# Layer normalisation of the full-width user groups moved off TensorE: block transposes and banded sums on VectorE, cross-quadrant gathers on ScalarE, centring and scaling on GpSimd, with the narrow last group on the earlier path

A Trainium2 kernel in raw Bass, reviewed for correctness before it was run.

## The reference

~~~python
import numpy as np
import jax
import jax.numpy as jnp
def _softmax(x, axis=-1):
    return jax.nn.softmax(x, axis=axis)
def _gelu(x):
    return jax.nn.gelu(x, approximate=True)
def _silu(x):
    return jax.nn.silu(x)
def _sigmoid(x):
    return jax.nn.sigmoid(x)
def _layernorm(x, axis=-1, eps=1e-05):
    m = jnp.mean(x, axis=axis, keepdims=True)
    v = jnp.var(x, axis=axis, keepdims=True)
    return (x - m) / jnp.sqrt(v + eps)
def _scatter_add(tgt, idx, src, axis=0):
    return tgt.at[idx].add(src)
def _segment_sum(src, seg, n):
    return jax.ops.segment_sum(src, seg, n)
kernel_name = 'mk_adj_resnorm_d1_adj_r2_b98219'
def setup_inputs(seed: int=0):
    np.random.seed(seed)
    _w = jnp.asarray
    def _rec_inputs():
        import jax
        import jax.numpy as jnp
        _gk = jax.random.key(seed)
        x = -8.776e-05 + 1 * jax.random.normal(jax.random.fold_in(_gk, 1), (10000, 128), jnp.float32)
        _a = jax.random.bernoulli(jax.random.fold_in(_gk, 2), 0.0016, (10000, 10000))
        _a = jnp.logical_or(_a, jnp.eye(10000, dtype=bool))
        _af = _a.astype(jnp.float32)
        _af = _af * jax.random.uniform(jax.random.fold_in(_gk, 3), (10000, 10000), jnp.float32, 0.05, 1)
        adj = _af
        return (x, adj)
    x, adj = _rec_inputs()
    def _L0_gnn_setup():
        import jax, jax.numpy as jnp
        import numpy as np
        N_USER = 10000
        N_ITEM = 10000
        HID = 128
        key = jax.random.key(seed)
        k1, k2, k3, k4, k5, k6, k7 = jax.random.split(key, 7)
        scale = 1.0 / np.sqrt(HID)
        return {'user_feat': jax.random.normal(k1, (N_USER, HID), dtype=jnp.float32), 'item_feat': jax.random.normal(k2, (N_ITEM, HID), dtype=jnp.float32), 'adj': jax.random.uniform(k3, (N_USER, N_ITEM), dtype=jnp.float32), 'W_item': jax.random.uniform(k4, (HID, HID), dtype=jnp.float32, minval=-scale, maxval=scale), 'b_item': jax.random.uniform(k5, (HID,), dtype=jnp.float32, minval=-scale, maxval=scale), 'W_user': jax.random.uniform(k6, (HID, HID), dtype=jnp.float32, minval=-scale, maxval=scale), 'b_user': jax.random.uniform(k7, (HID,), dtype=jnp.float32, minval=-scale, maxval=scale)}
    _L0_gnn_all = _L0_gnn_setup()
    _L0_gnn_in = {k: v for k, v in _L0_gnn_all.items() if k in ('item_feat', 'W_item', 'b_item', 'W_user', 'b_user')}
    del _L0_gnn_all
    return {'x': x, 'adj': adj, 'L0_gnn_item_feat': _L0_gnn_in['item_feat'], 'L0_gnn_W_item': _L0_gnn_in['W_item'], 'L0_gnn_b_item': _L0_gnn_in['b_item'], 'L0_gnn_W_user': _L0_gnn_in['W_user'], 'L0_gnn_b_user': _L0_gnn_in['b_user']}
def reference(x, adj, L0_gnn_item_feat, L0_gnn_W_item, L0_gnn_b_item, L0_gnn_W_user, L0_gnn_b_user):
    import jax
    import jax.numpy as jnp
    def _L0_gnn_ref(user_feat, item_feat, adj, W_item, b_item, W_user, b_user):
        import jax, jax.numpy as jnp
        import numpy as np
        N_USER = 10000
        N_ITEM = 10000
        HID = 128
        h = item_feat @ W_item.T + b_item
        b = user_feat @ W_user.T + b_user
        return jax.nn.relu(adj @ h + b)
    x = _layernorm(x + _L0_gnn_ref(x, L0_gnn_item_feat, adj, L0_gnn_W_item, L0_gnn_b_item, L0_gnn_W_user, L0_gnn_b_user), axis=-1)
    return x
_drawn_inputs = setup_inputs
def setup_inputs(seed=0):
    import zlib
    import numpy as np
    out = dict(_drawn_inputs(seed))
    spreads = {}
    factors = {}
    for name, (base, spread) in spreads.items():
        noise = np.random.default_rng([zlib.crc32(name.encode()), seed]).standard_normal(out[name].shape)
        drawn = base * np.exp(spread * noise) if base else spread * noise
        out[name] = jnp.asarray(drawn.astype(out[name].dtype))
    for name, factor in factors.items():
        out[name] = (out[name] * factor).astype(out[name].dtype)
    return out
~~~

## The kernel before

This version passed the check below.

~~~python
from contextlib import ExitStack
import concourse.bass as bass
from concourse import mybir
F32 = mybir.dt.float32
F32R = mybir.dt.float32r
ALU = mybir.AluOpType
ACT = mybir.ActivationFunctionType
P = 128
N_USER = 10000
N_ITEM = 10000
HID = 128
EPS = 1e-5
WIDE = 512
NARROW = N_USER % WIDE
GROUPS = N_USER // WIDE + 1
LOOP_PAIRS = (GROUPS - 4) // 2
BLOCKS = WIDE // P
FULL = N_ITEM // P
TAIL = N_ITEM - FULL * P
USER = FULL
PER_TILE = 4
TILES = (FULL + 2) // PER_TILE
LAST = TILES - 1
LAST_FULL = FULL - LAST * PER_TILE
AT_USER, AT_FULL = 1, 2
PACK_HI, PACK_LO, PACK_HI_AGAIN = 0, 32, 64
PACKS = (PACK_HI, PACK_LO, PACK_HI_AGAIN)
HALVES = ((0, 2), (2, PER_TILE))
STEPS = TILES + 1
ADJ_RING = 5
PART_RING = 4
ITEM_RING = 4
H_RING = 4
H_PS_RING = 4
LEAD = 4
WARM = 5
RELU_AT = 4
ADD_X_AT = 5
TURN_AT = 7
STATS_AT, MOMENTS_AT = 8, 9
STD_AT = 11
RSTD_AT, SHIFT_AT = 12, 13
NORM_AT = 15
LOAD_X_AT = 10
STORE_AT = 2
def later(g, n):
    return not isinstance(g, int) or g >= n
def width(g):
    return NARROW if isinstance(g, int) and g == GROUPS - 1 else WIDE
def blocks(g):
    return -(-width(g) // P)
def adj_count(g, t):
    return g * 16 * (TILES // ADJ_RING) + 16 * (t // ADJ_RING + 1)
def steps_to(g, t):
    if t < 0:
        return steps_to(g - 1, TILES + t)
    return g * STEPS + t + 2 + (1 if t == LAST else 0)
def full_chunks(t):
    return PER_TILE if t < LAST else LAST_FULL
def chunk(t, c):
    if t < LAST:
        return t * PER_TILE + c
    return USER if c == AT_USER else t * PER_TILE + c - AT_FULL
def parts(g, t):
    steps = steps_to(g, t)
    if t == LAST:
        return [(range(AT_USER, AT_FULL), steps - 1), (range(AT_FULL, PER_TILE), steps)]
    if t == 0 and not later(g, 1):
        return [(range(*HALVES[0]), steps - 1), (range(*HALVES[1]), steps)]
    return [(range(PER_TILE), steps)]
def gnn_kernel(nc, adj_t, adj_tail, x_t, adj_narrow, tail_narrow, x_narrow, item_t, weights, out):
    with ExitStack() as ctx:
        def sb(name, shape, dt=F32):
            return ctx.enter_context(nc.sbuf_tensor(name, shape, dt))
        def psum(name, shape):
            return ctx.enter_context(nc.psum_tensor(name, shape, F32))
        def sem(name):
            return ctx.enter_context(nc.semaphore(name))
        adj = sb("adj", [P, ADJ_RING, PER_TILE, WIDE])
        adj_hi = sb("adj_hi", [P, PART_RING, PER_TILE, WIDE], F32R)
        adj_lo = sb("adj_lo", [P, PART_RING, PER_TILE, WIDE], F32R)
        tail_in = sb("tail_in", [P, WIDE])
        tail_pack = sb("tail_pack", [P, WIDE], F32R)
        xg = sb("xg", [P, WIDE])
        h_hi = sb("h_hi", [P, USER + 1, HID], F32R)
        h_lo = sb("h_lo", [P, USER + 1, HID], F32R)
        h_pack = sb("h_pack", [P, HID], F32R)
        h_full = sb("h_full", [P, H_RING, PER_TILE, HID])
        items = sb("items", [P, ITEM_RING, PER_TILE * P])
        w_all = sb("w_all", [P, 2 * HID + 2])
        bias_item = sb("bias_item", [P, HID])
        eps = sb("eps", [P, 1])
        ident = sb("ident", [P, P])
        stats = sb("stats", [P, BLOCKS, 6])
        moments = sb("moments", [P, BLOCKS, 2])
        std = sb("std", [P, BLOCKS])
        rstd = sb("rstd", [P, BLOCKS])
        shift = sb("shift", [P, BLOCKS])
        items_tail = items[:, LAST % ITEM_RING, LAST_FULL * P:LAST_FULL * P + P]
        z_t = items[:, 0, :]
        normed = items[:, 1, :].rearrange("p (b n) -> p b n", b=BLOCKS)
        w_item = w_all[:, 0:HID]
        w_user = w_all[:, HID:2 * HID]
        bias_user = w_all[:, 2 * HID:2 * HID + 1]
        b_item = w_all[:, 2 * HID + 1:2 * HID + 2]
        acc = [psum(f"acc{i}", [P, 512]) for i in range(2)]
        z_ps = psum("z_ps", [P, BLOCKS, HID])
        h_ps = [psum(f"h_ps{i}", [P, PER_TILE, HID]) for i in range(H_PS_RING)]
        bias_ps = psum("bias_ps", [P, HID])
        adj_landed = [sem(f"adj_landed{i}") for i in range(ADJ_RING)]
        half_landed = sem("half_landed")
        item_landed = [sem(f"item_landed{i}") for i in range(ITEM_RING)]
        items_tail_landed = sem("items_tail_landed")
        tail_landed = sem("tail_landed")
        x_landed = sem("x_landed")
        weights_landed = sem("weights_landed")
        out_stored = sem("out_stored")
        ident_zeroed = sem("ident_zeroed")
        ident_ready = sem("ident_ready")
        items_tail_zeroed = sem("items_tail_zeroed")
        tail_in_zeroed = sem("tail_in_zeroed")
        pads_ready = sem("pads_ready")
        bias_spread = sem("bias_spread")
        bias_ready = sem("bias_ready")
        h_product = sem("h_product")
        h_full_made = sem("h_full_made")
        w_hi_made = sem("w_hi_made")
        w_lo_made = sem("w_lo_made")
        h_hi_made = sem("h_hi_made")
        h_lo_made = sem("h_lo_made")
        h_pack_made = sem("h_pack_made")
        hi_made = sem("hi_made")
        lo_made = sem("lo_made")
        tile_done = sem("tile_done")
        relu_done = sem("relu_done")
        z_added = sem("z_added")
        z_turned = sem("z_turned")
        stats_done = sem("stats_done")
        moments_done = sem("moments_done")
        std_done = sem("std_done")
        rstd_done = sem("rstd_done")
        shift_done = sem("shift_done")
        out_ready = sem("out_ready")
        block = ctx.enter_context(nc.Block())
        @block.sync
        def _(sp):
            def load_items(t):
                if t >= ITEM_RING:
                    sp.wait_ge(h_product, t - ITEM_RING + 1)
                n = full_chunks(t) * P
                sp.dma_start(items[:, t % ITEM_RING, 0:n],
                             item_t[:, t * PER_TILE * P:t * PER_TILE * P + n]).then_inc(item_landed[t % ITEM_RING], 16)
            def load_items_tail():
                sp.wait_ge(items_tail_zeroed, 1)
                for at in PACKS:
                    sp.dma_start(items_tail[:, at:at + TAIL], item_t[:, FULL * P:N_ITEM]).then_inc(items_tail_landed, 16)
            def load_adj(g, t):
                if later(g, 1) or t >= ADJ_RING:
                    sp.wait_ge(lo_made, steps_to(g, t - ADJ_RING))
                n = full_chunks(t)
                u = width(g)
                tail_rows = adj_tail[g] if u == WIDE else tail_narrow
                full_rows = adj_t[g] if u == WIDE else adj_narrow
                if t == LAST:
                    if not later(g, 1):
                        sp.wait_ge(tail_in_zeroed, 1)
                    for at in PACKS:
                        sp.dma_start(tail_in[at:at + TAIL, 0:u], tail_rows).then_inc(tail_landed, 16)
                sp.dma_start(adj[:, t % ADJ_RING, PER_TILE - n:PER_TILE, 0:u],
                             full_rows[:, t * PER_TILE:t * PER_TILE + n, :]).then_inc(adj_landed[t % ADJ_RING], 16)
            def load_first_halves():
                for (a, b), landed in zip(HALVES, (half_landed, adj_landed[0])):
                    sp.dma_start(adj[:, 0, a:b, :], adj_t[0, :, a:b, :]).then_inc(landed, 16)
            def load_x(g):
                if later(g, 1):
                    sp.wait_ge(z_added, g)
                u = width(g)
                sp.dma_start(xg[:, 0:u], x_t[g] if u == WIDE else x_narrow).then_inc(x_landed, 16)
            def store(g):
                sp.wait_ge(out_ready, g + 1)
                n = blocks(g)
                sp.dma_start(out[g, :, 0:n, :], normed[:, 0:n, :]).then_inc(out_stored, 16)
            def load_group(g):
                for t in range(TILES):
                    if t == STORE_AT and later(g, 2):
                        store(g - 2)
                    if t == LOAD_X_AT:
                        load_x(g)
                    load_adj(g, t)
            for t in range(LEAD):
                load_items(t)
            load_first_halves()
            load_items(LEAD)
            load_adj(0, 1)
            load_items(LEAD + 1)
            for t in range(2, TILES):
                if t + LEAD < TILES:
                    load_items(t + LEAD)
                if t + LEAD == LAST:
                    load_items_tail()
                if t == LOAD_X_AT:
                    load_x(0)
                load_adj(0, t)
            load_group(1)
            with sp.Fori(1, LOOP_PAIRS + 1) as i:
                load_group(2 * i)
                load_group(2 * i + 1)
            load_group(GROUPS - 2)
            load_group(GROUPS - 1)
            store(GROUPS - 2)
            store(GROUPS - 1)
            sp.wait_ge(out_stored, 16 * GROUPS)
        @block.tensor
        def _(pe):
            def warm_up():
                pe.wait_ge(ident_ready, 1)
                for b in range(WARM):
                    nc.tensor.matmul(z_ps[:, b % BLOCKS, :], ident[:, :], ident[:, :], start=True, stop=True)
            def spread_bias():
                pe.wait_ge(weights_landed, 16)
                nc.tensor.matmul(bias_ps[:, :], b_item.to_broadcast([P, P]), ident[:, :],
                                 start=True, stop=True).then_inc(bias_spread, 1)
            def project_items(t):
                pe.wait_ge(item_landed[t % ITEM_RING], 16 * (t // ITEM_RING + 1))
                if t >= H_PS_RING:
                    pe.wait_ge(h_full_made, t - H_PS_RING + 1)
                n = full_chunks(t)
                for c in range(n):
                    mm = nc.tensor.matmul(h_ps[t % H_PS_RING][:, c, :], items[:, t % ITEM_RING, c * P:c * P + P],
                                          w_item, start=True, stop=True)
                if t == LAST:
                    pe.wait_ge(items_tail_landed, 16 * len(PACKS))
                    mm = nc.tensor.matmul(h_ps[t % H_PS_RING][:, n, :], items_tail, w_item,
                                          start=True, stop=True)
                mm.then_inc(h_product, 1)
            def tile_product(g, t, parity):
                s = t % PART_RING
                u = width(g)
                into = acc[parity][:, 0:u]
                for places, steps in parts(g, t):
                    pe.wait_ge(hi_made, steps)
                    for c in places:
                        k = chunk(t, c)
                        nc.tensor.matmul(into, h_hi[:, k, :], adj_hi[:, s, c, 0:u], start=(k == 0), stop=False)
                        nc.tensor.matmul(into, h_lo[:, k, :], adj_hi[:, s, c, 0:u], start=False, stop=False)
                    pe.wait_ge(lo_made, steps)
                    if t == LAST and AT_USER in places:
                        nc.tensor.matmul(into, h_pack[:, :], tail_pack[:, 0:u], start=False, stop=False)
                    for c in places:
                        mm = nc.tensor.matmul(into, h_hi[:, chunk(t, c), :], adj_lo[:, s, c, 0:u],
                                              start=False, stop=(t == LAST and c == PER_TILE - 1))
                mm.then_inc(tile_done, 1)
            def turn_back(g):
                pe.wait_ge(z_added, g + 1)
                if later(g, 1):
                    pe.wait_ge(out_ready, g)
                for b in range(blocks(g)):
                    mm = nc.tensor.transpose(z_ps[:, b, :], z_t[:, b * P:b * P + P], ident[:, :])
                mm.then_inc(z_turned, 1)
            def group(g, parity):
                if later(g, 2):
                    pe.wait_ge(relu_done, g - 1)
                for t in range(TILES):
                    if t == TURN_AT:
                        turn_back(g - 1)
                    tile_product(g, t, parity)
            warm_up()
            spread_bias()
            for t in range(LEAD):
                project_items(t)
            for t in range(TILES):
                if t >= 1 and t + LEAD - 1 < TILES:
                    project_items(t + LEAD - 1)
                if t == LAST:
                    pe.wait_ge(w_lo_made, 1)
                    pe.wait_ge(h_pack_made, 1)
                pe.wait_ge(h_lo_made, t + 1)
                tile_product(0, t, 0)
            pe.wait_ge(pads_ready, 1)
            group(1, 1)
            with pe.Fori(1, LOOP_PAIRS + 1) as i:
                group(2 * i, 0)
                group(2 * i + 1, 1)
            group(GROUPS - 2, 0)
            group(GROUPS - 1, 1)
            turn_back(GROUPS - 1)
        @block.scalar
        def _(act):
            def split_hi(g, t):
                a, s = t % ADJ_RING, t % PART_RING
                u = width(g)
                start = 0
                if later(g, 1) or t >= PART_RING:
                    act.wait_ge(tile_done, g * TILES + t - PART_RING + 1)
                if t == LAST:
                    act.wait_ge(tail_landed, 16 * len(PACKS) * (g + 1))
                    nc.scalar.copy(tail_pack[:, 0:u], tail_in[:, 0:u])
                    act.wait_ge(x_landed, 16 * (g + 1))
                    nc.scalar.copy(adj_hi[:, s, AT_USER, 0:u], xg[:, 0:u]).then_inc(hi_made, 1)
                    start = AT_FULL
                act.wait_ge(adj_landed[a], adj_count(g, t))
                nc.scalar.copy(adj_hi[:, s, start:, 0:u], adj[:, a, start:, 0:u]).then_inc(hi_made, 1)
            def split_hi_half(half):
                a, b = HALVES[half]
                act.wait_ge(adj_landed[0] if half else half_landed, 16)
                nc.scalar.copy(adj_hi[:, 0, a:b, :], adj[:, 0, a:b, :]).then_inc(hi_made, 1)
            def split_h(t):
                n = full_chunks(t)
                act.wait_ge(h_full_made, t + 1)
                if t == LAST:
                    nc.scalar.copy(h_pack[:, :], h_full[:, t % H_RING, n, :])
                nc.scalar.copy(h_hi[:, t * PER_TILE:t * PER_TILE + n, :],
                               h_full[:, t % H_RING, 0:n, :]).then_inc(h_hi_made, 1)
            def relu(g, parity):
                act.wait_ge(tile_done, (g + 1) * TILES)
                if later(g, 1):
                    act.wait_ge(z_turned, g)
                u = width(g)
                nc.scalar.activation(z_t[:, 0:u], acc[parity][:, 0:u], ACT.Relu,
                                     bias=bias_user).then_inc(relu_done, 1)
            def deviation(g):
                act.wait_ge(moments_done, g + 1)
                nc.scalar.activation(std[:, :], moments[:, :, 1], ACT.Sqrt, bias=eps[:, 0:1]).then_inc(std_done, 1)
            def normalise(g):
                act.wait_ge(shift_done, g + 1)
                if later(g, 1):
                    act.wait_ge(out_stored, 16 * g)
                for b in range(blocks(g)):
                    ins = nc.scalar.activation(normed[:, b, :], z_ps[:, b, :], ACT.Identity,
                                               bias=shift[:, b:b + 1], scale=rstd[:, b:b + 1])
                ins.then_inc(out_ready, 1)
            def group(g, parity):
                for t in range(TILES):
                    split_hi(g, t)
                    if t == RELU_AT:
                        relu(g - 1, 1 - parity)
                    if t == STD_AT:
                        deviation(g - 1)
                    if t == NORM_AT:
                        normalise(g - 1)
            act.dma_start(w_all[:, :], weights).then_inc(weights_landed, 16)
            for t in range(LEAD - 1):
                split_h(t)
            split_hi_half(0)
            split_hi_half(1)
            for t in range(1, TILES):
                if t == LAST:
                    act.wait_ge(weights_landed, 16)
                    nc.scalar.copy(h_hi[:, USER, :], w_user).then_inc(w_hi_made, 1)
                split_hi(0, t)
                if t + LEAD - 2 < TILES:
                    split_h(t + LEAD - 2)
            act.wait_ge(pads_ready, 1)
            group(1, 1)
            with act.Fori(1, LOOP_PAIRS + 1) as i:
                group(2 * i, 0)
                group(2 * i + 1, 1)
            group(GROUPS - 2, 0)
            group(GROUPS - 1, 1)
            relu(GROUPS - 1, 1)
            deviation(GROUPS - 1)
            normalise(GROUPS - 1)
        @block.gpsimd
        def _(pool):
            nc.gpsimd.memset(ident[:, :], 0.0).then_inc(ident_zeroed, 1)
            pool.wait_ge(ident_zeroed, 1)
            nc.gpsimd.affine_select(out=ident[:, :], in_=ident[:, :], compare_op=ALU.not_equal, fill=1.0,
                                    base=0, pattern=[[-1, P]], channel_multiplier=1).then_inc(ident_ready, 1)
            for t in range(TILES):
                n = full_chunks(t)
                k = t * PER_TILE
                if t == LAST - LEAD:
                    pool.wait_ge(h_product, LAST - ITEM_RING + 1)
                    nc.gpsimd.memset(items_tail, 0.0).then_inc(items_tail_zeroed, 1)
                pool.wait_ge(h_hi_made, t + 1)
                nc.gpsimd.tensor_tensor(h_lo[:, k:k + n, :], h_full[:, t % H_RING, 0:n, :],
                                        h_hi[:, k:k + n, :].bitcast(F32), ALU.subtract).then_inc(h_lo_made, 1)
            again = slice(PACK_HI_AGAIN, PACK_HI_AGAIN + TAIL)
            pool.wait_ge(h_lo_made, TILES)
            nc.gpsimd.tensor_tensor(h_pack[again, :], h_full[again, LAST % H_RING, LAST_FULL, :],
                                    h_pack[again, :].bitcast(F32), ALU.subtract).then_inc(h_pack_made, 1)
            pool.wait_ge(h_pack_made, 1)
            pool.wait_ge(w_hi_made, 1)
            nc.gpsimd.tensor_tensor(h_lo[:, USER, :], w_user, h_hi[:, USER, :].bitcast(F32),
                                    ALU.subtract).then_inc(w_lo_made, 1)
        @block.vector
        def _(dve):
            def add_item_bias(t):
                n = full_chunks(t) + (1 if t == LAST else 0)
                s = t % H_RING
                if t >= H_RING:
                    dve.wait_ge(h_lo_made, t - H_RING + 1)
                dve.wait_ge(h_product, t + 1)
                nc.vector.tensor_tensor(h_full[:, s, 0:n, :], h_ps[t % H_PS_RING][:, 0:n, :],
                                        bias_item[:, None, :].to_broadcast([P, n, HID]),
                                        ALU.add).then_inc(h_full_made, 1)
            def split_lo(g, t):
                a, s = t % ADJ_RING, t % PART_RING
                u = width(g)
                start = 0
                if t == LAST:
                    low = slice(PACK_LO, PACK_LO + TAIL)
                    dve.wait_ge(hi_made, steps_to(g, t) - 1)
                    nc.vector.tensor_tensor(tail_pack[low, 0:u], tail_in[low, 0:u],
                                            tail_pack[low, 0:u].bitcast(F32), ALU.subtract)
                    nc.vector.tensor_tensor(adj_lo[:, s, AT_USER, 0:u], xg[:, 0:u],
                                            adj_hi[:, s, AT_USER, 0:u].bitcast(F32),
                                            ALU.subtract).then_inc(lo_made, 1)
                    start = AT_FULL
                dve.wait_ge(hi_made, steps_to(g, t))
                nc.vector.tensor_tensor(adj_lo[:, s, start:, 0:u], adj[:, a, start:, 0:u],
                                        adj_hi[:, s, start:, 0:u].bitcast(F32), ALU.subtract).then_inc(lo_made, 1)
            def split_lo_half(half):
                a, b = HALVES[half]
                dve.wait_ge(hi_made, half + 1)
                nc.vector.tensor_tensor(adj_lo[:, 0, a:b, :], adj[:, 0, a:b, :],
                                        adj_hi[:, 0, a:b, :].bitcast(F32), ALU.subtract).then_inc(lo_made, 1)
            def add_x(g):
                dve.wait_ge(relu_done, g + 1)
                u = width(g)
                nc.vector.tensor_tensor(z_t[:, 0:u], z_t[:, 0:u], xg[:, 0:u], ALU.add).then_inc(z_added, 1)
            def statistics(g):
                dve.wait_ge(z_turned, g + 1)
                for b in range(blocks(g)):
                    ins = nc.vector.bn_stats(stats[:, b, :], z_ps[:, b, :])
                ins.then_inc(stats_done, 1)
            def aggregate(g):
                if later(g, 1):
                    dve.wait_ge(out_ready, g)
                dve.wait_ge(stats_done, g + 1)
                dve.nop(nofuse=True)
                for b in range(blocks(g)):
                    ins = nc.vector.bn_aggr(moments[:, b, :], stats[:, b, :])
                ins.then_inc(moments_done, 1)
            def reciprocal(g):
                dve.wait_ge(std_done, g + 1)
                nc.vector.reciprocal(rstd[:, :], std[:, :]).then_inc(rstd_done, 1)
            def mean_shift(g):
                dve.wait_ge(rstd_done, g + 1)
                nc.vector.scalar_tensor_tensor(out=shift[:, :], in0=moments[:, :, 0], scalar=-1.0,
                                               in1=rstd[:, :], op0=ALU.mult, op1=ALU.mult).then_inc(shift_done, 1)
            def group(g):
                for t in range(TILES):
                    split_lo(g, t)
                    if t == ADD_X_AT:
                        add_x(g - 1)
                    if t == STATS_AT:
                        statistics(g - 1)
                    if t == MOMENTS_AT:
                        aggregate(g - 1)
                    if t == RSTD_AT:
                        reciprocal(g - 1)
                    if t == SHIFT_AT:
                        mean_shift(g - 1)
            nc.vector.memset(tail_in[:, :], 0.0).then_inc(tail_in_zeroed, 1)
            nc.vector.memset(eps[:, :], EPS).then_inc(pads_ready, 1)
            dve.wait_ge(bias_spread, 1)
            nc.vector.tensor_copy(bias_item[:, :], bias_ps[:, :]).then_inc(bias_ready, 1)
            dve.wait_ge(bias_ready, 1)
            for t in range(LEAD):
                add_item_bias(t)
            split_lo_half(0)
            split_lo_half(1)
            for t in range(1, TILES):
                split_lo(0, t)
                if t + LEAD - 1 < TILES:
                    add_item_bias(t + LEAD - 1)
            group(1)
            with dve.Fori(1, LOOP_PAIRS + 1) as i:
                group(2 * i)
                group(2 * i + 1)
            group(GROUPS - 2)
            group(GROUPS - 1)
            add_x(GROUPS - 1)
            statistics(GROUPS - 1)
            aggregate(GROUPS - 1)
            reciprocal(GROUPS - 1)
            mean_shift(GROUPS - 1)
def kernel(x, adj, L0_gnn_item_feat, L0_gnn_W_item, L0_gnn_b_item, L0_gnn_W_user, L0_gnn_b_user):
    import numpy as np
    import concourse.bacc as bacc
    from concourse.bass_utils import run_bass_kernel_spmd
    full = FULL * P
    wide = N_USER - NARROW
    adj, x = np.asarray(adj), np.asarray(x)
    groups = adj[:wide].reshape(GROUPS - 1, WIDE, N_ITEM)
    arrays = {
        "adj_t": np.ascontiguousarray(groups[:, :, :full].reshape(GROUPS - 1, WIDE, FULL, P).transpose(0, 3, 2, 1)),
        "adj_tail": np.ascontiguousarray(groups[:, :, full:].transpose(0, 2, 1)),
        "x_t": np.ascontiguousarray(x[:wide].reshape(GROUPS - 1, WIDE, HID).transpose(0, 2, 1)),
        "adj_narrow": np.ascontiguousarray(adj[wide:, :full].reshape(NARROW, FULL, P).transpose(2, 1, 0)),
        "tail_narrow": np.ascontiguousarray(adj[wide:, full:].T),
        "x_narrow": np.ascontiguousarray(x[wide:].T),
        "item_t": np.ascontiguousarray(np.asarray(L0_gnn_item_feat).T),
        "weights": np.concatenate([np.asarray(L0_gnn_W_item).T, np.asarray(L0_gnn_W_user).T,
                                   np.asarray(L0_gnn_b_user)[:, None], np.asarray(L0_gnn_b_item)[:, None]], axis=1),
    }
    nc = bacc.Bacc("TRN2", target_bir_lowering=False, num_devices=1)
    args = [nc.dram_tensor(n, v.shape, mybir.dt.from_np(v.dtype), kind="ExternalInput").ap() for n, v in arrays.items()]
    out = nc.dram_tensor("out", (GROUPS, P, BLOCKS, HID), F32, kind="ExternalOutput").ap()
    gnn_kernel(nc, *args, out)
    r = run_bass_kernel_spmd(nc, [arrays], core_ids=[0])
    got = r.results[0]["out"]
    return got.transpose(0, 2, 1, 3).reshape(GROUPS * WIDE, HID)[:N_USER].copy()
~~~

## The change

The change takes the four TensorE transposes per group out of the matmul stream. For the 19 wide groups, VectorE transposes `z_t` in 32×32 blocks and sums each band of 32 features. ScalarE gathers the four quadrant sums onto partitions 0–31 and spreads the mean and reciprocal deviation back, and GpSimd centres and scales the result in place. Wide groups are stored in the block-transposed layout and reordered on the host, while the narrow group 19 keeps the PE transpose with `bn_stats` and writes to its own output `out_last`.

~~~diff
--- before.py
+++ after.py
@@ -5,8 +5,11 @@
 F32R = mybir.dt.float32r
 ALU = mybir.AluOpType
 ACT = mybir.ActivationFunctionType
 P = 128
+SQ = 32
+QUADS = P // SQ
+BANDS = 512 // SQ
 N_USER = 10000
 N_ITEM = 10000
 HID = 128
 EPS = 1e-5
@@ -35,13 +38,20 @@
 LEAD = 4
 WARM = 5
 RELU_AT = 4
 ADD_X_AT = 5
-TURN_AT = 7
-STATS_AT, MOMENTS_AT = 8, 9
-STD_AT = 11
-RSTD_AT, SHIFT_AT = 12, 13
-NORM_AT = 15
+TURN_AT = 6
+SUM_AT = 7
+GATHER_SUMS_AT = 8
+TOTAL_AT = 9
+SPREAD_MEAN_AT = 10
+SQUARE_AT = 12
+SUM_SQUARES_AT = 13
+GATHER_SQUARES_AT = 14
+TOTAL_SQUARES_AT = 15
+STD_AT = 15
+RSTD_AT = 16
+SPREAD_RSTD_AT = 17
 LOAD_X_AT = 10
 STORE_AT = 2
 def later(g, n):
     return not isinstance(g, int) or g >= n
@@ -67,9 +77,9 @@
         return [(range(AT_USER, AT_FULL), steps - 1), (range(AT_FULL, PER_TILE), steps)]
     if t == 0 and not later(g, 1):
         return [(range(*HALVES[0]), steps - 1), (range(*HALVES[1]), steps)]
     return [(range(PER_TILE), steps)]
-def gnn_kernel(nc, adj_t, adj_tail, x_t, adj_narrow, tail_narrow, x_narrow, item_t, weights, out):
+def gnn_kernel(nc, adj_t, adj_tail, x_t, adj_narrow, tail_narrow, x_narrow, item_t, weights, out, out_last):
     with ExitStack() as ctx:
         def sb(name, shape, dt=F32):
             return ctx.enter_context(nc.sbuf_tensor(name, shape, dt))
         def psum(name, shape):
@@ -90,16 +100,26 @@
         w_all = sb("w_all", [P, 2 * HID + 2])
         bias_item = sb("bias_item", [P, HID])
         eps = sb("eps", [P, 1])
         ident = sb("ident", [P, P])
+        part = sb("part", [P, BANDS])
+        gathered = sb("gathered", [SQ, QUADS, BANDS])
+        total = sb("total", [SQ, BANDS])
+        std_32 = sb("std_32", [SQ, BANDS])
+        rstd_32 = sb("rstd_32", [SQ, BANDS])
+        minus_mean = sb("minus_mean", [P, BANDS])
+        rstd_all = sb("rstd_all", [P, BANDS])
         stats = sb("stats", [P, BLOCKS, 6])
         moments = sb("moments", [P, BLOCKS, 2])
         std = sb("std", [P, BLOCKS])
         rstd = sb("rstd", [P, BLOCKS])
         shift = sb("shift", [P, BLOCKS])
         items_tail = items[:, LAST % ITEM_RING, LAST_FULL * P:LAST_FULL * P + P]
         z_t = items[:, 0, :]
-        normed = items[:, 1, :].rearrange("p (b n) -> p b n", b=BLOCKS)
+        z_b = items[:, 1, :].rearrange("p (n j) -> p n j", j=SQ)
+        normed_last = items[:, 1, :].rearrange("p (b n) -> p b n", b=BLOCKS)
+        centred = items[:, 2, :].rearrange("p (n j) -> p n j", j=SQ)
+        squares = items[:, 3, :].rearrange("p (n j) -> p n j", j=SQ)
         w_item = w_all[:, 0:HID]
         w_user = w_all[:, HID:2 * HID]
         bias_user = w_all[:, 2 * HID:2 * HID + 1]
         b_item = w_all[:, 2 * HID + 1:2 * HID + 2]
@@ -134,8 +154,17 @@
         tile_done = sem("tile_done")
         relu_done = sem("relu_done")
         z_added = sem("z_added")
         z_turned = sem("z_turned")
+        summed = sem("summed")
+        gathered_in = sem("gathered_in")
+        totalled = sem("totalled")
+        mean_spread = sem("mean_spread")
+        centred_made = sem("centred_made")
+        squared = sem("squared")
+        std_32_done = sem("std_32_done")
+        rstd_32_done = sem("rstd_32_done")
+        rstd_spread = sem("rstd_spread")
         stats_done = sem("stats_done")
         moments_done = sem("moments_done")
         std_done = sem("std_done")
         rstd_done = sem("rstd_done")
@@ -177,10 +206,13 @@
                 u = width(g)
                 sp.dma_start(xg[:, 0:u], x_t[g] if u == WIDE else x_narrow).then_inc(x_landed, 16)
             def store(g):
                 sp.wait_ge(out_ready, g + 1)
-                n = blocks(g)
-                sp.dma_start(out[g, :, 0:n, :], normed[:, 0:n, :]).then_inc(out_stored, 16)
+                if isinstance(g, int) and g == GROUPS - 1:
+                    n = blocks(g)
+                    sp.dma_start(out_last, normed_last[:, 0:n, :]).then_inc(out_stored, 16)
+                else:
+                    sp.dma_start(out[g], items[:, 1, :]).then_inc(out_stored, 16)
             def load_group(g):
                 for t in range(TILES):
                     if t == STORE_AT and later(g, 2):
                         store(g - 2)
@@ -251,19 +283,15 @@
                                               start=False, stop=(t == LAST and c == PER_TILE - 1))
                 mm.then_inc(tile_done, 1)
             def turn_back(g):
                 pe.wait_ge(z_added, g + 1)
-                if later(g, 1):
-                    pe.wait_ge(out_ready, g)
                 for b in range(blocks(g)):
                     mm = nc.tensor.transpose(z_ps[:, b, :], z_t[:, b * P:b * P + P], ident[:, :])
                 mm.then_inc(z_turned, 1)
             def group(g, parity):
                 if later(g, 2):
                     pe.wait_ge(relu_done, g - 1)
                 for t in range(TILES):
-                    if t == TURN_AT:
-                        turn_back(g - 1)
                     tile_product(g, t, parity)
             warm_up()
             spread_bias()
             for t in range(LEAD):
@@ -317,28 +345,67 @@
                     act.wait_ge(z_turned, g)
                 u = width(g)
                 nc.scalar.activation(z_t[:, 0:u], acc[parity][:, 0:u], ACT.Relu,
                                      bias=bias_user).then_inc(relu_done, 1)
-            def deviation(g):
-                act.wait_ge(moments_done, g + 1)
+            def gather(n):
+                act.wait_ge(summed, n)
+                if later(n, 2):
+                    act.wait_ge(totalled, n - 1)
+                for q in range(QUADS):
+                    ins = nc.scalar.copy(gathered[:, q, :], part[q * SQ:q * SQ + SQ, :])
+                ins.then_inc(gathered_in, 1)
+            def spread_mean(g):
+                act.wait_ge(totalled, 2 * g + 1)
+                if later(g, 1):
+                    act.wait_ge(centred_made, g)
+                for q in range(QUADS):
+                    ins = nc.scalar.mul(minus_mean[q * SQ:q * SQ + SQ, :], total[:, :], -1.0 / HID)
+                ins.then_inc(mean_spread, 1)
+            def square(g):
+                act.wait_ge(centred_made, g + 1)
+                if later(g, 1):
+                    act.wait_ge(summed, 2 * g)
+                nc.scalar.activation(squares, centred, ACT.Square).then_inc(squared, 1)
+            def deviation_32(g):
+                act.wait_ge(totalled, 2 * g + 2)
+                if later(g, 1):
+                    act.wait_ge(rstd_32_done, g)
+                nc.scalar.activation(std_32[:, :], total[:, :], ACT.Sqrt, bias=eps[0:SQ, 0:1],
+                                     scale=1.0 / HID).then_inc(std_32_done, 1)
+            def spread_rstd(g):
+                act.wait_ge(rstd_32_done, g + 1)
+                if later(g, 1):
+                    act.wait_ge(out_ready, g)
+                for q in range(QUADS):
+                    ins = nc.scalar.copy(rstd_all[q * SQ:q * SQ + SQ, :], rstd_32[:, :])
+                ins.then_inc(rstd_spread, 1)
+            def deviation_last():
+                act.wait_ge(moments_done, 1)
                 nc.scalar.activation(std[:, :], moments[:, :, 1], ACT.Sqrt, bias=eps[:, 0:1]).then_inc(std_done, 1)
-            def normalise(g):
-                act.wait_ge(shift_done, g + 1)
-                if later(g, 1):
-                    act.wait_ge(out_stored, 16 * g)
+            def normalise_last(g):
+                act.wait_ge(shift_done, 1)
+                act.wait_ge(out_stored, 16 * g)
                 for b in range(blocks(g)):
-                    ins = nc.scalar.activation(normed[:, b, :], z_ps[:, b, :], ACT.Identity,
+                    ins = nc.scalar.activation(normed_last[:, b, :], z_ps[:, b, :], ACT.Identity,
                                                bias=shift[:, b:b + 1], scale=rstd[:, b:b + 1])
                 ins.then_inc(out_ready, 1)
             def group(g, parity):
                 for t in range(TILES):
                     split_hi(g, t)
                     if t == RELU_AT:
                         relu(g - 1, 1 - parity)
+                    if t == GATHER_SUMS_AT:
+                        gather(2 * (g - 1) + 1)
+                    if t == SPREAD_MEAN_AT:
+                        spread_mean(g - 1)
+                    if t == SQUARE_AT:
+                        square(g - 1)
+                    if t == GATHER_SQUARES_AT:
+                        gather(2 * (g - 1) + 2)
                     if t == STD_AT:
-                        deviation(g - 1)
-                    if t == NORM_AT:
-                        normalise(g - 1)
+                        deviation_32(g - 1)
+                    if t == SPREAD_RSTD_AT:
+                        spread_rstd(g - 1)
             act.dma_start(w_all[:, :], weights).then_inc(weights_landed, 16)
             for t in range(LEAD - 1):
                 split_h(t)
             split_hi_half(0)
@@ -357,10 +424,10 @@
                 group(2 * i + 1, 1)
             group(GROUPS - 2, 0)
             group(GROUPS - 1, 1)
             relu(GROUPS - 1, 1)
-            deviation(GROUPS - 1)
-            normalise(GROUPS - 1)
+            deviation_last()
+            normalise_last(GROUPS - 1)
         @block.gpsimd
         def _(pool):
             nc.gpsimd.memset(ident[:, :], 0.0).then_inc(ident_zeroed, 1)
             pool.wait_ge(ident_zeroed, 1)
@@ -382,8 +449,25 @@
             pool.wait_ge(h_pack_made, 1)
             pool.wait_ge(w_hi_made, 1)
             nc.gpsimd.tensor_tensor(h_lo[:, USER, :], w_user, h_hi[:, USER, :].bitcast(F32),
                                     ALU.subtract).then_inc(w_lo_made, 1)
+            def centre_and_scale(g):
+                pool.wait_ge(z_turned, g + 1)
+                pool.wait_ge(mean_spread, g + 1)
+                if later(g, 1):
+                    pool.wait_ge(out_ready, g)
+                nc.gpsimd.tensor_tensor(centred, z_b, minus_mean[:, :, None].to_broadcast([P, BANDS, SQ]),
+                                        ALU.add).then_inc(centred_made, 1)
+                pool.wait_ge(centred_made, g + 1)
+                pool.wait_ge(rstd_spread, g + 1)
+                nc.gpsimd.tensor_tensor(z_b, centred, rstd_all[:, :, None].to_broadcast([P, BANDS, SQ]),
+                                        ALU.mult).then_inc(out_ready, 1)
+            centre_and_scale(0)
+            with pool.Fori(1, LOOP_PAIRS + 1) as i:
+                centre_and_scale(2 * i - 1)
+                centre_and_scale(2 * i)
+            centre_and_scale(GROUPS - 3)
+            centre_and_scale(GROUPS - 2)
         @block.vector
         def _(dve):
             def add_item_bias(t):
                 n = full_chunks(t) + (1 if t == LAST else 0)
@@ -418,41 +502,73 @@
             def add_x(g):
                 dve.wait_ge(relu_done, g + 1)
                 u = width(g)
                 nc.vector.tensor_tensor(z_t[:, 0:u], z_t[:, 0:u], xg[:, 0:u], ALU.add).then_inc(z_added, 1)
-            def statistics(g):
+            def turn(g):
+                dve.wait_ge(z_added, g + 1)
+                if later(g, 1):
+                    dve.wait_ge(out_stored, 16 * g)
+                nc.vector.transpose(items[:, 1, :], z_t).then_inc(z_turned, 1)
+            def sum_bands(g):
+                dve.wait_ge(z_turned, g + 1)
+                if later(g, 1):
+                    dve.wait_ge(gathered_in, 2 * g)
+                nc.vector.tensor_reduce(part[:, :], z_b, mybir.AxisListType.X, ALU.add).then_inc(summed, 1)
+            def sum_square_bands(g):
+                dve.wait_ge(squared, g + 1)
+                dve.wait_ge(gathered_in, 2 * g + 1)
+                nc.vector.tensor_reduce(part[:, :], squares, mybir.AxisListType.X, ALU.add).then_inc(summed, 1)
+            def total_sums(g):
+                dve.wait_ge(gathered_in, 2 * g + 1)
+                if later(g, 1):
+                    dve.wait_ge(std_32_done, g)
+                nc.vector.tensor_reduce(total[:, :], gathered[:, :, :].rearrange("p q n -> p n q"),
+                                        mybir.AxisListType.X, ALU.add).then_inc(totalled, 1)
+            def total_squares(g):
+                dve.wait_ge(gathered_in, 2 * g + 2)
+                dve.wait_ge(mean_spread, g + 1)
+                nc.vector.tensor_reduce(total[:, :], gathered[:, :, :].rearrange("p q n -> p n q"),
+                                        mybir.AxisListType.X, ALU.add).then_inc(totalled, 1)
+            def reciprocal_32(g):
+                dve.wait_ge(std_32_done, g + 1)
+                if later(g, 1):
+                    dve.wait_ge(rstd_spread, g)
+                nc.vector.reciprocal(rstd_32[:, :], std_32[:, :]).then_inc(rstd_32_done, 1)
+            def statistics_last(g):
                 dve.wait_ge(z_turned, g + 1)
                 for b in range(blocks(g)):
                     ins = nc.vector.bn_stats(stats[:, b, :], z_ps[:, b, :])
                 ins.then_inc(stats_done, 1)
-            def aggregate(g):
-                if later(g, 1):
-                    dve.wait_ge(out_ready, g)
-                dve.wait_ge(stats_done, g + 1)
+            def aggregate_last(g):
+                dve.wait_ge(stats_done, 1)
                 dve.nop(nofuse=True)
                 for b in range(blocks(g)):
                     ins = nc.vector.bn_aggr(moments[:, b, :], stats[:, b, :])
                 ins.then_inc(moments_done, 1)
-            def reciprocal(g):
-                dve.wait_ge(std_done, g + 1)
+            def reciprocal_last():
+                dve.wait_ge(std_done, 1)
                 nc.vector.reciprocal(rstd[:, :], std[:, :]).then_inc(rstd_done, 1)
-            def mean_shift(g):
-                dve.wait_ge(rstd_done, g + 1)
+            def mean_shift_last():
+                dve.wait_ge(rstd_done, 1)
                 nc.vector.scalar_tensor_tensor(out=shift[:, :], in0=moments[:, :, 0], scalar=-1.0,
                                                in1=rstd[:, :], op0=ALU.mult, op1=ALU.mult).then_inc(shift_done, 1)
             def group(g):
                 for t in range(TILES):
                     split_lo(g, t)
                     if t == ADD_X_AT:
                         add_x(g - 1)
-                    if t == STATS_AT:
-                        statistics(g - 1)
-                    if t == MOMENTS_AT:
-                        aggregate(g - 1)
+                    if t == TURN_AT:
+                        turn(g - 1)
+                    if t == SUM_AT:
+                        sum_bands(g - 1)
+                    if t == TOTAL_AT:
+                        total_sums(g - 1)
+                    if t == SUM_SQUARES_AT:
+                        sum_square_bands(g - 1)
+                    if t == TOTAL_SQUARES_AT:
+                        total_squares(g - 1)
                     if t == RSTD_AT:
-                        reciprocal(g - 1)
-                    if t == SHIFT_AT:
-                        mean_shift(g - 1)
+                        reciprocal_32(g - 1)
             nc.vector.memset(tail_in[:, :], 0.0).then_inc(tail_in_zeroed, 1)
             nc.vector.memset(eps[:, :], EPS).then_inc(pads_ready, 1)
             dve.wait_ge(bias_spread, 1)
             nc.vector.tensor_copy(bias_item[:, :], bias_ps[:, :]).then_inc(bias_ready, 1)
@@ -471,12 +587,12 @@
                 group(2 * i + 1)
             group(GROUPS - 2)
             group(GROUPS - 1)
             add_x(GROUPS - 1)
-            statistics(GROUPS - 1)
-            aggregate(GROUPS - 1)
-            reciprocal(GROUPS - 1)
-            mean_shift(GROUPS - 1)
+            statistics_last(GROUPS - 1)
+            aggregate_last(GROUPS - 1)
+            reciprocal_last()
+            mean_shift_last()
 def kernel(x, adj, L0_gnn_item_feat, L0_gnn_W_item, L0_gnn_b_item, L0_gnn_W_user, L0_gnn_b_user):
     import numpy as np
     import concourse.bacc as bacc
     from concourse.bass_utils import run_bass_kernel_spmd
@@ -496,9 +612,11 @@
                                    np.asarray(L0_gnn_b_user)[:, None], np.asarray(L0_gnn_b_item)[:, None]], axis=1),
     }
     nc = bacc.Bacc("TRN2", target_bir_lowering=False, num_devices=1)
     args = [nc.dram_tensor(n, v.shape, mybir.dt.from_np(v.dtype), kind="ExternalInput").ap() for n, v in arrays.items()]
-    out = nc.dram_tensor("out", (GROUPS, P, BLOCKS, HID), F32, kind="ExternalOutput").ap()
-    gnn_kernel(nc, *args, out)
+    out = nc.dram_tensor("out", (GROUPS - 1, P, WIDE), F32, kind="ExternalOutput").ap()
+    out_last = nc.dram_tensor("out_last", (P, blocks(GROUPS - 1), HID), F32, kind="ExternalOutput").ap()
+    gnn_kernel(nc, *args, out, out_last)
     r = run_bass_kernel_spmd(nc, [arrays], core_ids=[0])
-    got = r.results[0]["out"]
-    return got.transpose(0, 2, 1, 3).reshape(GROUPS * WIDE, HID)[:N_USER].copy()
+    got = r.results[0]["out"].reshape(GROUPS - 1, QUADS, SQ, BANDS, SQ).transpose(0, 3, 2, 1, 4)
+    last = r.results[0]["out_last"].transpose(1, 0, 2).reshape(-1, HID)[:NARROW]
+    return np.concatenate([got.reshape(wide, HID), last])
~~~

## The check

The check is the build for the chip, then a run in the instruction-level simulator with its race detector on. The run must end, and the outputs must be finite and agree with the reference within bounds. The ways it can end:

A. it passes
B. a data race: two accesses to the same memory (SBUF, PSUM or DRAM) that nothing orders, a PSUM bank conflict among them
C. a semaphore race: a wait that different increments can meet, or an increment or clear that is not ordered with a wait and can change what the wait sees
D. deadlock or hang: instructions wait on each other for ever, whether the build finds the cycle, the simulator stops, or the run times out
E. NaN or inf turns up in an output or on the way
F. wrong values: finite, but they differ from the reference by more than the check allows
G. a read of memory that was never written or still holds another tile's data, or an access out of bounds
H. the build refuses the kernel: no space, an operand or instruction that the hardware rules do not allow, or a check of the builder such as low-precision accumulation
I. the chip stops the program with an error

## The review, before the run

Constants: GROUPS 20, NARROW 272, LOOP_PAIRS 8, TILES 20, BLOCKS 4, BANDS 16, `blocks(19)` = 3.

**SBUF space (least trusted).** All `sb(...)` tensors stay open in one ExitStack. Bytes per partition before the change:
- `adj` 40960, `adj_hi` and `adj_lo` 32768 each: 106496.
- `tail_in`, `tail_pack`, `xg` at 2048 each: 112640.
- `h_hi` and `h_lo` at 79·128·4 = 40448 each: 193536.
- `h_pack` 512, `h_full` 8192, `items` 8192: 210432.
- `w_all` 1032, `bias_item` 512, `eps` 4, `ident` 512: 212492.
- `stats` 96, `moments` 32, `std`, `rstd`, `shift` at 16 each: 212668.

The Trainium skill's SBUF page gives 224 KiB less 16 KiB of DMA scratch, so about 208 KiB usable. The old kernel fits with about 160 bytes left, before any alignment. Its aliasing of `z_t` and `normed` onto `items` also suggests a tight budget.

The change adds `part` 64, `gathered` 256, `total` 64, `std_32` 64, `rstd_32` 64, `minus_mean` 64 and `rstd_all` 64, which is 640 bytes. A 32-partition tensor still reserves its bytes on every partition. Nothing is removed, since `stats` to `shift` remain. The new sum is 213308, over by about 480, so the allocation should be refused at build. Larger buffers (`z_b`, `centred`, `squares`) are aliased, but these small ones are not.

**Uninitialised read, if the build succeeds.** `aggregate_last(19)` writes `moments` for only three blocks. `deviation_last` reads `moments[:, :, 1]`, all four. Earlier groups used to fill block 3; now no group does. NaN then enters `std[:, 3]`, `rstd[:, 3]` and `shift[:, 3]`. `normalise_last` reads only blocks 0–2, so the output stays finite, but the NaN appears on the way.

**Buffers, checked safe.**
- `z_t`: `relu(g)` waits `z_turned >= g`, `turn(g)` waits `z_added >= g+1`.
- `z_b`: `turn(g)` waits `out_stored >= 16*g`, and the store waits `out_ready >= g+1`, so one store is in flight at a time.
- `centred`: the next Pool write follows `rstd_spread`, which is transitively after `square` read it.
- `squares`: `act.wait_ge(summed, 2 * g)` covers the previous reduction.
- `part`: guarded by `gathered_in` at 2g and 2g+1. `gathered`: guarded by `totalled >= n-1`.
- `total`: the second write waits `mean_spread`; the next group's first write waits `std_32_done`.
- `minus_mean` and `rstd_all` wait `centred_made` and `out_ready`; `std_32` and `rstd_32` are guarded both ways.
- Slots 1–3 of `items` are reused only after `relu(0)` saw `tile_done >= 20`, past the last projection.

**Counts.** Pool covers 0, 1–16 in the loop, then 17 and 18: 19 increments of `out_ready`, with ScalarE adding the 20th after `out_stored >= 304`. `z_turned` gets 19 from VectorE. PE's 20th follows `z_added >= 20`, which VectorE issues after `sum_bands(18)` waited for 19. No wait can be met by the wrong increment. The final `out_stored` wait is 320, matching 20 stores.

**Deadlock.** Inside a group the chain goes relu 4, add 5, turn 6, sum 7, gather 8, total 9, mean 10, square 12, sum 13, gather 14, total and deviation 15, reciprocal 16, spread 17. At 15, ScalarE has already issued `split_hi(g, 15)`, so VectorE can reach `total_squares`. `store(g-2)` at tile 2 of load group g needs only work from group g-1, whose tiles are already loaded. No cycle.

**Layout and numerics.** `z_b[32q+i, n, j]` holds user 32n+i, feature 32q+j. The host transpose `(0, 3, 2, 1, 4)` undoes that. Mean and variance both use 1/128 and the variance is two-pass; the accuracy is fine.

**PSUM.** Eight banks, unchanged; `z_ps` is now used only by the warm-up and group 19.

Chances: A 4%, B 3%, C 1%, D 2%, E 14%, F 2%, G 7%, H 66%, I 1%.
Forecast: H.

## The result

The version was refused by the build.

~~~text
AssertionError: ran out of SBUF while allocating tensor gathered (dt.float32[32, 4, 16]); need 256B, have 224B (base=229120, top=229344)
  line 618, in kernel: gnn_kernel(nc, *args, out, out_last)
  line 105, in gnn_kernel: gathered = sb("gathered", [SQ, QUADS, BANDS])
  line 84, in sb: return ctx.enter_context(nc.sbuf_tensor(name, shape, dt))
~~~

## The repair

A later version passed the same check. Against the failing version:

~~~diff
--- before.py
+++ after.py
@@ -33,7 +33,6 @@
 ADJ_RING = 5
 PART_RING = 4
 ITEM_RING = 4
-H_RING = 4
 H_PS_RING = 4
 LEAD = 4
 WARM = 5
@@ -93,9 +92,11 @@
         tail_pack = sb("tail_pack", [P, WIDE], F32R)
         xg = sb("xg", [P, WIDE])
         h_hi = sb("h_hi", [P, USER + 1, HID], F32R)
+        with nc.sbuf_tensor("h_full", [P, USER + 1, HID], F32) as h_full:
+            pass
         h_lo = sb("h_lo", [P, USER + 1, HID], F32R)
         h_pack = sb("h_pack", [P, HID], F32R)
-        h_full = sb("h_full", [P, H_RING, PER_TILE, HID])
+        h_tail = sb("h_tail", [P, HID])
         items = sb("items", [P, ITEM_RING, PER_TILE * P])
         w_all = sb("w_all", [P, 2 * HID + 2])
         bias_item = sb("bias_item", [P, HID])
@@ -108,11 +109,11 @@
         rstd_32 = sb("rstd_32", [SQ, BANDS])
         minus_mean = sb("minus_mean", [P, BANDS])
         rstd_all = sb("rstd_all", [P, BANDS])
-        stats = sb("stats", [P, BLOCKS, 6])
-        moments = sb("moments", [P, BLOCKS, 2])
-        std = sb("std", [P, BLOCKS])
-        rstd = sb("rstd", [P, BLOCKS])
-        shift = sb("shift", [P, BLOCKS])
+        stats = sb("stats", [P, blocks(GROUPS - 1), 6])
+        moments = sb("moments", [P, blocks(GROUPS - 1), 2])
+        std = sb("std", [P, blocks(GROUPS - 1)])
+        rstd = sb("rstd", [P, blocks(GROUPS - 1)])
+        shift = sb("shift", [P, blocks(GROUPS - 1)])
         items_tail = items[:, LAST % ITEM_RING, LAST_FULL * P:LAST_FULL * P + P]
         z_t = items[:, 0, :]
         z_b = items[:, 1, :].rearrange("p (n j) -> p n j", j=SQ)
@@ -336,9 +337,9 @@
                 n = full_chunks(t)
                 act.wait_ge(h_full_made, t + 1)
                 if t == LAST:
-                    nc.scalar.copy(h_pack[:, :], h_full[:, t % H_RING, n, :])
-                nc.scalar.copy(h_hi[:, t * PER_TILE:t * PER_TILE + n, :],
-                               h_full[:, t % H_RING, 0:n, :]).then_inc(h_hi_made, 1)
+                    nc.scalar.copy(h_pack[:, :], h_tail[:, :])
+                k = t * PER_TILE
+                nc.scalar.copy(h_hi[:, k:k + n, :], h_full[:, k:k + n, :]).then_inc(h_hi_made, 1)
             def relu(g, parity):
                 act.wait_ge(tile_done, (g + 1) * TILES)
                 if later(g, 1):
@@ -440,11 +441,11 @@
                     pool.wait_ge(h_product, LAST - ITEM_RING + 1)
                     nc.gpsimd.memset(items_tail, 0.0).then_inc(items_tail_zeroed, 1)
                 pool.wait_ge(h_hi_made, t + 1)
-                nc.gpsimd.tensor_tensor(h_lo[:, k:k + n, :], h_full[:, t % H_RING, 0:n, :],
+                nc.gpsimd.tensor_tensor(h_lo[:, k:k + n, :], h_full[:, k:k + n, :],
                                         h_hi[:, k:k + n, :].bitcast(F32), ALU.subtract).then_inc(h_lo_made, 1)
             again = slice(PACK_HI_AGAIN, PACK_HI_AGAIN + TAIL)
             pool.wait_ge(h_lo_made, TILES)
-            nc.gpsimd.tensor_tensor(h_pack[again, :], h_full[again, LAST % H_RING, LAST_FULL, :],
+            nc.gpsimd.tensor_tensor(h_pack[again, :], h_tail[again, :],
                                     h_pack[again, :].bitcast(F32), ALU.subtract).then_inc(h_pack_made, 1)
             pool.wait_ge(h_pack_made, 1)
             pool.wait_ge(w_hi_made, 1)
@@ -470,12 +471,12 @@
         @block.vector
         def _(dve):
             def add_item_bias(t):
-                n = full_chunks(t) + (1 if t == LAST else 0)
-                s = t % H_RING
-                if t >= H_RING:
-                    dve.wait_ge(h_lo_made, t - H_RING + 1)
+                n = full_chunks(t)
+                k = t * PER_TILE
                 dve.wait_ge(h_product, t + 1)
-                nc.vector.tensor_tensor(h_full[:, s, 0:n, :], h_ps[t % H_PS_RING][:, 0:n, :],
+                if t == LAST:
+                    nc.vector.tensor_tensor(h_tail[:, :], h_ps[t % H_PS_RING][:, n, :], bias_item[:, :], ALU.add)
+                nc.vector.tensor_tensor(h_full[:, k:k + n, :], h_ps[t % H_PS_RING][:, 0:n, :],
                                         bias_item[:, None, :].to_broadcast([P, n, HID]),
                                         ALU.add).then_inc(h_full_made, 1)
             def split_lo(g, t):
~~~

## Which parts matter

Each of these was run through the same check:

- only the part of the repair at lines 96 to 98 (from `h_lo = sb("h_lo", [P, USER + 1, HID], F32R)`) of the failing version: was refused by the build ("IndexError: too many indices for AP: access pattern is 3-dimensional, but 4 were indexed /   line 620, in kernel: gnn_kernel(nc, *args, out, out_last) /   line 317, in gnn_kernel: @block.scalar")
- only the part of the repair at lines 111 to 115 (from `stats = sb("stats", [P, BLOCKS, 6])`) of the failing version: was refused by the build, as before
- only the part of the repair at lines 443 to 443 (from `nc.gpsimd.tensor_tensor(h_lo[:, k:k + n, :], h_full[:, t % H_RING, 0:n`) of the failing version: was refused by the build, as before
- the repair without its part at lines 36 to 36 (from `H_RING = 4`) of the failing version: passed the check
- the repair without its part at lines 111 to 115 (from `stats = sb("stats", [P, BLOCKS, 6])`) of the failing version: read memory that it had not written, or went out of bounds ("RuntimeError: Attempt to read data for sbuf tensor moments (id: 30) accessed memory that's partially uninitialized")

## Why

**The fault.** The change adds seven small tensors to an SBUF that was almost full: `part`, `gathered`, `total`, `std_32`, `rstd_32`, `minus_mean` and `rstd_all`. Nothing is taken away for them. `stats`, `moments`, `std`, `rstd` and `shift` stay, because group 19 still uses them. The `sb` helper enters every tensor into one `ExitStack`, so all of them are held at once.

**The arithmetic of the message.** The tool reports `base=229120, top=229344`, which leaves 224 bytes.
- `gathered` is `[SQ, QUADS, BANDS]` of fp32. It covers only 32 partitions, but costs 4·16·4 = 256 bytes on every partition.
- `part`, allocated just before it, took 64. So 288 bytes were free after `ident`.
- The old kernel needed only 96 + 32 + 3·16 = 176 bytes from there, which fits.
- The new kernel needs 640 for the seven and then the same 176, which is 816. It is at least 528 bytes short, and `gathered` is where it runs out.

**What removes it.** The repair frees the ring `h_full = sb("h_full", [P, H_RING, PER_TILE, HID])`, 8192 bytes. It opens `h_full` with `with nc.sbuf_tensor(...) as h_full: pass`, so its space is released at once. The next allocation, `h_lo`, has the same size, 79·128·4 = 40448 bytes, and can take the same place. `h_lo` is then made over `h_full`, tile by tile. The padded last chunk moves to `h_tail`, 512 bytes; index 78, which would be its place, is `USER`, where `h_lo` holds the low part of `w_user`. The net gain is 7680 bytes.

This part alone (lines 96 to 98) gets past every allocation and fails in `@block.scalar` with `too many indices for AP`. The old code still indexes `h_full` with four indices. The edits in `split_h`, the GpSimd block and `add_item_bias` are therefore its necessary companions. Changing the GpSimd line 443 alone left the refusal as before. The ring wait `dve.wait_ge(h_lo_made, t - H_RING + 1)` goes because no tile's place is used again for another tile.

This is a cure: the space is really freed, and the whole repair passed.

**A second fault behind the first.** Lines 111 to 115, which shrink the five tensors to `blocks(GROUPS - 1)` = 3, do not cure the shortage. Alone they were refused as before, since those tensors come after `gathered`. Without them the repaired kernel stops with `sbuf tensor moments (id: 30) accessed memory that's partially uninitialized`. `aggregate_last` writes three blocks, while `deviation_last` reads `moments[:, :, 1]`, formerly four. In the old kernel the wide groups had filled the fourth. The trim removes that read, whose result `normalise_last` never used.

**Unrelated.** Dropping `H_RING = 4` is tidying; the repair without it passed.

**Not settled.** The message does not show how the allocator rounds sizes or where it starts. A smaller repair, such as placing the seven tensors in dead bytes elsewhere and trimming the five, was not run.

## On a chip

The build refuses the kernel, so no program reaches a chip. The limit is not only the checker's: the skill's SBUF page gives 224 KiB of active memory per partition on trn2, about 208 KiB of it usable after the DMA scratch, with an unbacked address hole above the active part.

## The review in hindsight

The review named the cause and the letter. The deciding step was adding every `sb(...)` tensor per partition, counting a 32-partition tensor in full, and noticing "Nothing is removed, since `stats` to `shift` remain."

The raw sum was a little kind. Against 212992 it leaves room for `gathered` (212812) and first overruns at `rstd_32` (213004), while the tool stopped at `gathered`. The conclusion did not depend on such a gap.

One smaller flaw lies in the second finding. The unwritten fourth block of `moments` was found correctly from `aggregate_last` and `deviation_last`, but the review let it flow on: "NaN then enters `std[:, 3]`". The repair without its trim shows the simulator refusing the read itself as partially uninitialized. The chances of 14% for E and 7% for G were therefore the wrong way round for that fault.

## What to carry to other kernels

When a change adds tensors to a kernel that holds everything open at once, add up the bytes per partition against the usable SBUF, and count a tensor on 32 partitions as if it used all 128. Small tensors matter when only a few hundred bytes are free. When work is moved away from most groups, also check what those groups used to write for the remaining one: a whole-tensor read such as `moments[:, :, 1]` may have relied on them.
